# A change to a kernel

A Trainium2 kernel in raw Bass. Each change is traced through the code before it is run; then its result is given, and at the end why.

## The inputs

From the reference program:

~~~python
kernel_name = 'mk_decoder_preln_d1_seqx_r4_3c2e36'
~~~

The reference program's inputs, by name, type and shape:

~~~text
x: float32 [8, 256, 512]
ctx_2048: float32 [8, 256, 512]
mask_BxSx4224_bf0: bool [8, 256, 1056]
L0_attn_w_qkv: float32 [512, 1536]
L0_attn_w_out: float32 [512, 512]
L0_xattn_wq: float32 [512, 512]
L0_xattn_wk: float32 [512, 512]
L0_xattn_wv: float32 [512, 512]
L0_xattn_wo: float32 [512, 512]
L0_ffn_wg: float32 [512, 8]
L0_ffn_W: float32 [8, 512, 512]
L0_ffn_b: float32 [8, 512]
~~~

## The kernel

This version passes the check below. Parts that the changes do not touch are left out, as marked.

~~~python
from contextlib import ExitStack
import concourse.bass as bass
from concourse import mybir
F32 = mybir.dt.float32
F32R = mybir.dt.float32r
BF16 = mybir.dt.bfloat16
I32 = mybir.dt.int32
U32 = mybir.dt.uint32
ALU = mybir.AluOpType
ACT = mybir.ActivationFunctionType
AX = mybir.AxisListType
P = 128
B, S, D = 8, 256, 512
DC = D // P
TB = S // P
NT = B * TB
H, HD = 16, 32
HG = P // HD
G = H // HG
E = 8
STAGED = 3
EPS = 1e-5
NEG = -1e10
BIG = 3e38
def free_ap(ap, offset, dims):
    return bass.AP(tensor=ap.tensor, offset=ap.offset + offset, ap=[list(ap.ap[0])] + dims)
def wait(engine, semaphore, value):
    if not isinstance(value, int) or value > 0:
        engine.wait_ge(semaphore, value)
def batch_rows(tensor, b):
    rows = tensor[b * S:(b + 1) * S, :] if isinstance(b, int) else tensor[bass.ds(b * S, S), :]
    return rows.rearrange("(t p) n -> p t n", p=P)
def three_pass(pe_matmul, out, lhs, rhs, first=True, last=True):
    (lh, ll), (rh, rl) = lhs, rhs
    steps = [(a, b) for a, b in zip(lh, rh)] + [(a, b) for a, b in zip(lh, rl)] + [(a, b) for a, b in zip(ll, rh)]
    for i, (a, b) in enumerate(steps):
        ins = pe_matmul(out, a, b, start=first and i == 0, stop=last and i == len(steps) - 1)
    return ins
def self_attention(nc, ident, x, w_qkv, w_out, x1, xin, xr, x1_out, x1_last_out, x1_first_in,
                   stage, stage_in, next_weights):
    scale = float(HD) ** -0.5
    GH = G // 2
    HEAD_IN = 16 * 3
    NPROB, NPT, NREST = 4, 8, 4
    with ExitStack() as cx:
        sb = lambda n, s, d=F32: cx.enter_context(nc.sbuf_tensor(n, s, d))
        ps = lambda n, s: cx.enter_context(nc.psum_tensor(n, s, F32))
        sem = lambda n: cx.enter_context(nc.semaphore(n))
        w_hi, w_lo = sb("wqkv_hi", [P, DC, 3 * D], F32R), sb("wqkv_lo", [P, DC, 3 * D], F32R)
        wo_hi, wo_lo = sb("wout_hi", [P, DC, D], F32R), sb("wout_lo", [P, DC, D], F32R)
        stats, mv = sb("a_stats", [P, TB, 6]), sb("a_mv", [P, TB, 2])
        veps, rstd, expo = sb("a_veps", [P, TB]), sb("a_rstd", [P, TB]), sb("a_expo", [P, TB])
        xn = sb("a_xn", [P, TB, D])
        xt_hi, xt_lo = sb("a_xt_hi", [P, DC, S], F32R), sb("a_xt_lo", [P, DC, S], F32R)
        qk = sb("qk", [P, 2, 4, GH, S], F32R)
        v_part = [sb(f"v_part{i}", [P, TB, D], BF16) for i in range(3)]
        v_rest = sb("v_rest", [P, TB, D // 2])
        mask = sb("mask", [P, 2 * P])
        nmax = sb("nmax", [P, H, TB])
        prob = sb("prob", [P, NPROB, 3 * P])
        rsum, rinv8 = sb("rsum", [P, G, TB, HG]), sb("rinv8", [P, G, TB, HG])
        rinv = sb("rinv", [P, TB, HG, HD])
        r_sb = o_sb = rinv[:].rearrange("p q j d -> p (q j d)")
        pt_part = [sb(f"pt_part{i}", [P, NPT, 3 * P], BF16) for i in range(3)]
        pt_rest = sb("pt_rest", [P, NREST, 3 * P])
        ot_hi, ot_lo = sb("ot_hi", [P, G, S], F32R), sb("ot_lo", [P, G, S], F32R)
        with ExitStack() as early:
            raw = early.enter_context(nc.sbuf_tensor("a_raw", [P, 4, DC, D], F32))
        stack = sb("stack", [3 * HD, 2, HG, 2, GH, S], F32R)
        job_ps = [ps(f"a_job{i}", [P, D]) for i in range(2)]
        s_ps = [ps(f"a_s{i}", [P, TB, S]) for i in range(2)]
        t_ps = [ps(f"a_t{i}", [P, 4 * P]) for i in range(2)]
        o_ps = [ps(f"a_o{i}", [P, 2, S]) for i in range(2)]
        x0_in, x_in, xr_in = sem("a_x0_in"), sem("a_x_in"), sem("a_xr_in")
        w_in = [sem(f"a_w_in{i}") for i in range(4)]
        consts, tick, tick_sp, tick_pool = sem("a_consts"), sem("a_tick"), sem("a_tick_sp"), sem("a_tick_pool")
        w_split_hi, w_split, wo_split = sem("w_split_hi"), sem("w_split"), sem("wo_split")
        ln_dve, ln_rstd, xn_ready = sem("a_ln_dve"), sem("a_ln_rstd"), sem("a_xn_ready")
        job_done, job_hi, job_ev = sem("a_job_done"), sem("a_job_hi"), sem("a_job_ev")
        stacked = [[sem(f"stacked_{half}_{j}") for j in range(HG)] for half in range(2)]
        s_done, mx_done, ex_done = sem("s_done"), sem("mx_done"), sem("ex_done")
        rinv8_done, rinv_done, t_done = sem("rinv8_done"), sem("rinv_done"), sem("t_done")
        pt_hi_done, pt_rest_done = sem("pt_hi_done"), sem("pt_rest_done")
        pt_mid_done, pt_done = sem("pt_mid_done"), sem("pt_done")
        v_mid_done, v_done = sem("v_mid_done"), sem("v_done")
        av_done, r_done, rs_done = sem("av_done"), sem("r_done"), sem("rs_done")
        on_done, ot_hi_done, ot_done = sem("on_done"), sem("ot_hi_done"), sem("ot_done")
        SLOTS = {0: ["q3"], 2: ["k3"], 4: ["w0"], 5: ["w1", "X0"], 6: ["X1"], 7: ["y0"], 8: ["y1"], 9: ["q0"], 10: ["k0"],
                 11: ["q1", "k1"], 12: ["u0"], 13: ["u1"], 14: ["q2"], 15: ["k2"]}
        OWN, LATE = ("q3", "k3", "w0", "w1"), ("y0", "y1")
        ORDER = [j for s in sorted(SLOTS) for j in SLOTS[s]]
        PROLOGUE = ["X0", "X1", "q0", "k0", "q1", "k1", "q2", "k2", "u0", "u1"]
        assert sorted(PROLOGUE) == sorted(j for j in ORDER if j not in OWN + LATE)
        JOBS, HI_JOBS = len(ORDER), len(ORDER) - len(LATE)
        assert JOBS % 2 == 0
        T_LAG, LO_LAG, RINV_LAG, AV_LAG, R_LAG, ON_LAG, OT_LAG = 2, 3, 3, 5, 5, 6, 7
        LO_JOB_LAG = 1
        PASSES = ((0, 0), (1, 0), (0, 1), (1, 1), (2, 0), (0, 2))
        EPILOGUE_SLOTS = 10
        SPLIT_AT = {"X0": 0, "q0": 1, "q2": 2}
        def w_part(w, i):
            return w[:, :, i * D:(i + 1) * D]
        def has(j, n):
            if not isinstance(n, int):
                return True
            return n >= 1 if j in LATE else n < B if j in OWN else n < B - 1
        def number(j, n):
            return [i for i in ORDER if has(i, n)].index(j)
        def job_at(j, n):
            if not isinstance(n, int):
                return len(PROLOGUE) - len(LATE) + n * JOBS + number(j, n)
            if n < 0:
                return PROLOGUE.index(j)
            return len(PROLOGUE) + sum(has(i, m) for m in range(n) for i in ORDER) + number(j, n)
        def hi_at(j, n):
            if isinstance(n, int) and n < 0:
                return PROLOGUE.index(j)
            order = [i for i in ORDER if has(i, n) and i not in LATE]
            return len(PROLOGUE) + n * HI_JOBS + order.index(j)
        def bank(j, n):
            return job_ps[(job_at(j, n) if isinstance(n, int) else len(PROLOGUE) - len(LATE) + number(j, n)) % 2]
        def jobs_of(slot, n):
            return [j for j in SLOTS.get(slot, []) if has(j, n)]
        def head_at(slot, lag, n):
            t = slot - lag
            if isinstance(n, int) and (n < 1 if t < 0 else n >= B):
                return None
            return t % H if t < H else None
        def group_at(slot, lag, n):
            a = head_at(slot, lag, n)
            return a // HG if a is not None and a % HG == HG - 1 else None
        def groups_before(slot, lag, n):
            return n * G + (slot - lag) // HG
        V_JOBS = 2 * TB
        def v_at(j, n):
            return TB + n * V_JOBS + int(j[1]) + (0 if j[0] == "w" else TB)
        def pe_job(j, n, tensor=nc.tensor):
            b, i = bank(j, n), int(j[1])
            toks = slice(i * P, (i + 1) * P)
            chunks = range(DC)
            if j[0] == "X":
                for c in chunks:
                    m = tensor.transpose(b[:, c * P:(c + 1) * P], xn[:, i, c * P:(c + 1) * P], ident[:])
            elif j[0] in "uw":
                o = 2 * D + (0 if j[0] == "u" else D // 2)
                cols = slice(o, o + D // 2)
                m = three_pass(tensor.matmul, b[:, 0:D // 2],
                               ([xt_hi[:, c, toks] for c in chunks], [xt_lo[:, c, toks] for c in chunks]),
                               ([w_hi[:, c, cols] for c in chunks], [w_lo[:, c, cols] for c in chunks]))
            elif j[0] == "y":
                m = three_pass(tensor.matmul, b[:, :],
                               ([ot_hi[:, c, toks] for c in chunks], [ot_lo[:, c, toks] for c in chunks]),
                               ([wo_hi[:, c, :] for c in chunks], [wo_lo[:, c, :] for c in chunks]))
            else:
                o = (0 if j[0] == "q" else D) + i * P
                m = three_pass(tensor.matmul, b[:, 0:S],
                               ([w_hi[:, c, o:o + P] for c in chunks], [w_lo[:, c, o:o + P] for c in chunks]),
                               ([xt_hi[:, c, :] for c in chunks], [xt_lo[:, c, :] for c in chunks]))
            m.then_inc(job_done, 1)
        def v_half(j):
            return slice(0, D // 2) if j[0] == "u" else slice(D // 2, D)
        def parts_of(j, n):
            b, i = bank(j, n), int(j[1])
            if j[0] == "X":
                cols = slice(i * P, (i + 1) * P)
                return [(xt_hi[:, :, cols], xt_lo[:, :, cols], b[:, :].rearrange("p (c n) -> p c n", c=DC))]
            if j[0] in "uw":
                half = v_half(j)
                return [(v_part[0][:, i, half], v_rest[:, i, :], b[:, 0:D // 2])]
            w = 0 if j[0] == "q" else 2
            at = lambda part: qk[:, i // GH, w + part, i % GH, :]
            return [(at(0), at(1), b[:, 0:S])]
        block = cx.enter_context(nc.Block())
        @block.sync
        def _(sp):
            sp.dma_start(xin[:], batch_rows(x, 0)).then_inc(x0_in, 16)
            for i, w in enumerate([w_qkv[:, j * D:(j + 1) * D] for j in range(3)] + [w_out]):
                sp.dma_start(raw[:, i, :, :], w.rearrange("(c p) n -> p c n", p=P)).then_inc(w_in[i], 16)
            for i, w in enumerate(next_weights):
                sp.dma_start(stage[i][:], w.rearrange("(c p) n -> p c n", p=P)).then_inc(stage_in[i], 16)
            def stack_half(half):
                for j in range(HG):
                    for r, parts in enumerate((slice(0, 3, 2), slice(1, 3), slice(0, 4, 3))):
                        dst = stack[HD * r:HD * (r + 1), half, j, :, :, :].bitcast(F32)
                        src = qk[HD * j:HD * (j + 1), half, parts, :, :].bitcast(F32)
                        sp.dma_start(dst.rearrange("p w g s -> p w (g s)"),
                                     src.rearrange("p w g s -> p w (g s)")).then_inc(stacked[half][j], 16)
            def batch(n):
                wait(sp, job_ev, job_at("k3", n) + 1)
                sp.sem_inc(tick_sp, 1)
                if isinstance(n, int) and n == 0:
                    sp.wait_ge(w_split, 3)
                    sp.wait_ge(wo_split, 2)
                wait(sp, s_done, n * H)
                stack_half(1)
                if not isinstance(n, int) or n < B - 2:
                    sp.wait_ge(xn_ready, (n + 2) * TB)
                    sp.dma_start(xin[:], batch_rows(x, n + 2)).then_inc(x_in, 16)
                elif n == B - 1:
                    sp.wait_ge(x1_out, 16)
                    sp.dma_start(xin[:], batch_rows(x1, 0)).then_inc(x1_first_in, 16)
                if not isinstance(n, int) or n > 0:
                    sp.wait_ge(job_ev, job_at("y1", n) + 1)
                    sp.dma_start(batch_rows(x1, n - 1), xr[:]).then_inc(x1_out, 16)
                    sp.wait_ge(x1_out, n * 16)
                    sp.dma_start(xr[:], batch_rows(x, n)).then_inc(xr_in, 16)
                if has("k1", n):
                    wait(sp, job_ev, job_at("k1", n) + 1)
                    sp.sem_inc(tick_sp, 1)
                    wait(sp, s_done, n * H + H // 2)
                    stack_half(0)
            sp.wait_ge(xn_ready, TB)
            sp.dma_start(xin[:], batch_rows(x, 1)).then_inc(x_in, 16)
            sp.dma_start(xr[:], batch_rows(x, 0)).then_inc(xr_in, 16)
            wait(sp, job_ev, job_at("k1", -1) + 1)
            sp.wait_ge(w_split, 2)
            stack_half(0)
            batch(0)
            with sp.Fori(1, B - 2) as n:
                batch(n)
            batch(B - 2)
            batch(B - 1)
            sp.wait_ge(job_ev, job_at("y1", B) + 1)
            sp.dma_start(batch_rows(x1, B - 1), xr[:]).then_inc(x1_last_out, 16)
        @block.gpsimd
        def _(pool):
            nc.gpsimd.memset(ident[:], 0.0).then_inc(consts, 1)
            nc.gpsimd.memset(mask[:], 0.0).then_inc(consts, 1)
            nc.gpsimd.memset(expo[:], -0.5).then_inc(consts, 1)
            pool.wait_ge(consts, 3)
            nc.gpsimd.affine_select(out=ident[:], in_=ident[:], compare_op=ALU.not_equal, fill=1.0, base=0,
                                    pattern=[[-1, P]], channel_multiplier=1).then_inc(consts, 1)
            nc.gpsimd.affine_select(out=mask[:, P:], in_=mask[:, P:], compare_op=ALU.is_ge, fill=NEG, base=0,
                                    pattern=[[-1, P]], channel_multiplier=1).then_inc(consts, 1)
            def next_rstd(k):
                pool.wait_ge(ln_dve, k * 5 + 5)
                nc.gpsimd.tensor_tensor(rstd[:], veps[:], expo[:], ALU.pow).then_inc(ln_rstd, 1)
            def v_lower_parts(j, n):
                i, half, before = int(j[1]), v_half(j), v_at(j, n)
                pool.wait_ge(job_ev, job_at(j, n) + 1)
                pool.sem_inc(tick_pool, 1)
                nc.gpsimd.tensor_copy(v_part[1][:, i, half], v_rest[:, i, :]).then_inc(v_mid_done, 1)
                pool.wait_ge(v_mid_done, before + 1)
                nc.gpsimd.tensor_tensor(v_part[2][:, i, half], v_rest[:, i, :], v_part[1][:, i, half],
                                        ALU.subtract).then_inc(v_done, 1)
            def slot(n, h):
                if h == 1 and head_at(h, 0, n) is not None and (not isinstance(n, int) or n < B - 1):
                    next_rstd(n + 1)
                t = head_at(h, LO_LAG, n)
                if t is not None:
                    pool.wait_ge(pt_rest_done, n * H + h - LO_LAG + 1)
                    pool.sem_inc(tick_pool, 1)
                    rest = pt_rest[:, t % NREST, :]
                    nc.gpsimd.tensor_copy(pt_part[1][:, t % NPT, :], rest).then_inc(pt_mid_done, 1)
                    pool.wait_ge(pt_mid_done, n * H + h - LO_LAG + 1)
                    nc.gpsimd.tensor_tensor(pt_part[2][:, t % NPT, :], rest, pt_part[1][:, t % NPT, :],
                                            ALU.subtract).then_inc(pt_done, 1)
                before = h - LO_JOB_LAG
                for j in jobs_of(before, n) if before >= 0 else jobs_of(H + before, n - 1 if isinstance(n, int) else n):
                    of = n if before >= 0 else n - 1
                    if j[0] in "uw" and not (isinstance(of, int) and of < 0):
                        v_lower_parts(j, of)
            next_rstd(0)
            pool.wait_ge(w_in[3], 16)
            nc.gpsimd.tensor_copy(wo_hi[:], raw[:, 3, :, :]).then_inc(wo_split, 1)
            pool.wait_ge(wo_split, 1)
            nc.gpsimd.tensor_tensor(wo_lo[:], raw[:, 3, :, :], wo_hi[:].bitcast(F32), ALU.subtract).then_inc(wo_split, 1)
            for j in PROLOGUE:
                if j[0] == "u":
                    v_lower_parts(j, -1)
            for h in range(H):
                slot(0, h)
            with pool.Fori(1, B - 1) as n:
                for h in range(H):
                    slot(n, h)
            for h in range(H):
                slot(B - 1, h)
            for h in range(EPILOGUE_SLOTS):
                slot(B, h)
        CONSTS = 5
        @block.scalar
        def _(act):
            def evac(j, n):
                act.wait_ge(job_done, job_at(j, n) + 1)
                if j in ("q0", "q2"):
                    for s in stacked["q0 q2".split().index(j)]:
                        wait(act, s, (n + 1) * HEAD_IN)
                if j == "u0":
                    wait(act, av_done, n * G + GH if not isinstance(n, int) or n >= 0 else 0)
                if j == "w0":
                    wait(act, av_done, n * G)
                pieces = parts_of(j, n)
                for i, (hi, _, src) in enumerate(pieces):
                    e = nc.scalar.copy(hi, src)
                e.then_inc(job_hi, 1)
            for j in PROLOGUE:
                if j in SPLIT_AT:
                    i = SPLIT_AT[j]
                    act.wait_ge(w_in[i], 16)
                    nc.scalar.copy(w_part(w_hi, i), raw[:, i, :, :]).then_inc(w_split_hi, 1)
                if j == "u0":
                    act.wait_ge(consts, CONSTS)
                evac(j, -1)
            def slot(n, h):
                e = head_at(h, 0, n)
                if e is not None:
                    g, j = divmod(e, HG)
                    act.wait_ge(mx_done, n * H + h + 1)
                    for q, cols in ((0, slice(0, P)), (1, slice(P, 3 * P))):
                        a = nc.scalar.activation(prob[:, e % NPROB, cols], prob[:, e % NPROB, cols], ACT.Exp, scale=-1.0,
                                                 bias=nmax[:, e, q:q + 1], accum_out=rsum[:, g, q, j:j + 1])
                    a.then_inc(ex_done, 1)
                for j in jobs_of(h, n):
                    if j not in LATE:
                        evac(j, n)
                t = head_at(h, T_LAG, n)
                if t is not None:
                    act.wait_ge(t_done, n * H + h - T_LAG + 1)
                    wait(act, av_done, groups_before(h, T_LAG + NPT, n) + 1)
                    nc.scalar.copy(pt_part[0][:, t % NPT, :], t_ps[t % 2][:, 0:3 * P]).then_inc(pt_hi_done, 1)
                g = group_at(h, R_LAG, n)
                if g is not None:
                    act.wait_ge(r_done, groups_before(h, R_LAG, n) + 1)
                    nc.scalar.copy(r_sb, o_ps[g % 2][:, 1, :]).then_inc(rs_done, 1)
                g = group_at(h, ON_LAG, n)
                if g is not None:
                    if g == 0 and not (isinstance(n, int) and n < 1):
                        act.wait_ge(job_done, job_at("y1", n) + 1)
                    act.wait_ge(on_done, groups_before(h, ON_LAG, n) + 1)
                    nc.scalar.copy(ot_hi[:, g, :], o_sb).then_inc(ot_hi_done, 1)
            for h in range(H):
                slot(0, h)
            with act.Fori(1, B - 1) as n:
                for h in range(H):
                    slot(n, h)
            for h in range(H):
                slot(B - 1, h)
            for h in range(EPILOGUE_SLOTS):
                slot(B, h)
        @block.tensor
        def _(pe):
            def job(j, n):
                if j == "X0":
                    pe.wait_ge(xn_ready, (n + 2) * TB)
                if j == "q0":
                    pe.wait_ge(job_ev, job_at("X1", n) + 1)
                if j == "y0":
                    pe.wait_ge(ot_done, n * G)
                wait(pe, job_ev, job_at(j, n) - 1)
                pe_job(j, n)
            pe.wait_ge(consts, 4)
            for j in PROLOGUE:
                if j in ("q0", "k0", "u0"):
                    pe.wait_ge(w_split, "qku".index(j[0]) + 1)
                job(j, -1)
            def slot(n, h):
                s = head_at(h, 0, n)
                if s is not None:
                    g, j = divmod(s, HG)
                    if s % (H // 2) < HG:
                        pe.wait_ge(stacked[g // GH][j], (n + 1) * HEAD_IN)
                    wait(pe, mx_done, n * H + h - 1)
                    for q in range(TB):
                        m = nc.tensor.matmul(s_ps[s % 2][:, q, :], stack[:, g // GH, j, 0, g % GH, q * P:(q + 1) * P],
                                             stack[:, g // GH, j, 1, g % GH, :], start=True, stop=True)
                    m.then_inc(s_done, 1)
                g = group_at(h, AV_LAG, n)
                if g is not None:
                    heads_by_values(g, h, n)
                for j in jobs_of(h, n):
                    job(j, n)
                t = head_at(h, T_LAG, n)
                if t is not None:
                    pe.wait_ge(ex_done, n * H + h - T_LAG + 1)
                    wait(pe, pt_rest_done, n * H + h - T_LAG - 1)
                    for o, cols in ((0, slice(2 * P, 3 * P)), (P, slice(0, P)), (2 * P, slice(P, 2 * P))):
                        m = nc.tensor.transpose(t_ps[t % 2][:, o:o + P], prob[:, t % NPROB, cols], ident[:])
                    m.then_inc(t_done, 1)
            def heads_by_values(g, h, n):
# ... lines 380 to 387 left out
                for a, z in PASSES:
                    for k, seen, cols in ((0, slice(0, S), slice(P, 3 * P)), (1, slice(P, S), slice(0, P))):
                        for j in range(HG):
                            at = (g * HG + j) * HD
                            m = nc.tensor.matmul(o_ps[g % 2][j * HD:(j + 1) * HD, 0, seen], v_part[a][:, k, at:at + HD],
                                                 pt_part[z][:, (g * HG + j) % NPT, cols],
                                                 start=(a, z, k) == (0, 0, 0), stop=(a, z, k) == (*last, 1))
                m.then_inc(av_done, 1)
                pe.wait_ge(rinv_done, before + 1)
                for q in range(TB):
                    m = nc.tensor.matmul(o_ps[g % 2][:, 1, q * P:(q + 1) * P],
                                         rinv[:, q, :, :].rearrange("p j d -> p (j d)"), ident[:],
                                         start=True, stop=True)
                m.then_inc(r_done, 1)
            for h in range(H):
# ... lines 403 to 412 left out
        def _(dve):
# ... lines 414 to 427 left out
            def norm_apply(k):
                dve.wait_ge(ln_rstd, k + 1)
                for t in range(TB):
                    nc.vector.tensor_scalar(xn[:, t, :], xin[:, t, :], mv[:, t, 0:1], rstd[:, t:t + 1],
                                            ALU.subtract, ALU.mult).then_inc(xn_ready, 1)
            def evac(j, n):
                dve.wait_ge(job_hi, hi_at(j, n) + 1)
                if j[0] in "uw":
                    wait(dve, v_done, v_at(j, n) - 1)
                for hi, lo, src in parts_of(j, n):
                    hi = hi.bitcast(F32) if hi.dtype == F32R else hi
                    m = nc.vector.tensor_tensor(lo, src, hi, ALU.subtract)
                m.then_inc(job_ev, 1)
            norm_stats(0)
            norm_apply(0)
# ... lines 443 to 451 left out
            def slot(n, h):
                before = h - LO_JOB_LAG
                for j in jobs_of(before, n) if before >= 0 else jobs_of(H + before, n - 1 if isinstance(n, int) else n):
# ... lines 455 to 457 left out
                    if j in LATE:
                        dve.wait_ge(job_done, job_at(j, of) + 1)
                        dve.wait_ge(xr_in, 16 * of)
                        xt = xr[:, int(j[1]), :]
                        nc.vector.tensor_tensor(xt, bank(j, of)[:, :], xt, ALU.add).then_inc(job_ev, 1)
                    else:
                        evac(j, of)
# ... lines 465 to 476 left out
                if t is not None:
                    dve.wait_ge(pt_hi_done, n * H + h - LO_LAG + 1)
                    wait(dve, pt_done, n * H + h - LO_LAG + 1 - NREST)
                    nc.vector.tensor_tensor(pt_rest[:, t % NREST, :], t_ps[t % 2][:, 0:3 * P],
                                            pt_part[0][:, t % NPT, :], ALU.subtract).then_inc(pt_rest_done, 1)
                g = group_at(h, ON_LAG, n)
                if g is not None:
# ... lines 484 to 513 left out
class Routing:
    SLOTS_OF = B * S
    ROWS = E * SLOTS_OF + (E + 3) * P
    STEPS = 9
    def __init__(self, nc, cx):
        sb = lambda n, s, d=F32: cx.enter_context(nc.sbuf_tensor("r_" + n, s, d))
        sem = lambda n: cx.enter_context(nc.semaphore("r_" + n))
        self.table = nc.dram_tensor("slots", [self.ROWS, 2], I32).ap()
# ... lines 522 to 526 left out
        self.before, self.ones = sb("before", [P, P], BF16), sb("ones", [P, P], BF16)
# ... lines 528 to 531 left out
        self.ranks_ps = cx.enter_context(nc.psum_tensor("r_ranks", [P, TB + 1, E], F32))
# ... lines 533 to 536 left out
    CONSTS = 8
# ... lines 538 to 569 left out
    def exponentials(self, nc, act, n):
        act.wait_ge(self.diff_done, n + 1)
        nc.scalar.activation(self.ex[:], self.diff[:], ACT.Exp).then_inc(self.ex_done, 1)
    def count(self, nc, pe, n):
        pe.wait_ge(self.onehot_done, n + 1)
        out, oh = self.ranks_ps, self.onehot
        nc.tensor.matmul(out[:, 0, :], self.before[:], oh[:, 0, :], start=True, stop=True)
        for t in range(TB):
            nc.tensor.matmul(out[:, t + 1, :], self.ones[:], oh[:, 0, :], start=True, stop=False)
            m = nc.tensor.matmul(out[:, t + 1, :], (self.before if t + 1 < TB else self.ones)[:], oh[:, 1, :],
                                 start=False, stop=True)
        m.then_inc(self.ranks_done, 1)
    assert TB == 2
    def place_tokens(self, nc, dve, n):
        done = n * self.STEPS
        dve.wait_ge(self.ranks_done, n + 1)
        nc.vector.tensor_tensor(self.place[:], self.ranks_ps[:, 0:TB, :], free_ap(self.next[:], 0, [[0, TB], [1, E]]),
                                ALU.add).then_inc(self.step, 1)
        dve.wait_ge(self.step, done + 6)
        nc.vector.tensor_tensor(self.place[:], self.place[:], self.onehot[:], ALU.mult).then_inc(self.step, 1)
        nc.vector.tensor_tensor(self.next[:], self.next[:], self.ranks_ps[:, TB, :], ALU.add).then_inc(self.step, 1)
        dve.wait_ge(self.step, done + 8)
        nc.vector.tensor_reduce(self.slot[:], self.place[:], AX.X, ALU.add).then_inc(self.step, 1)
        dve.wait_ge(self.step, done + 9)
        nc.vector.tensor_copy(self.slot_i[:], self.slot[:]).then_inc(self.slot_done, 1)
    def store_entries(self, nc, pool, tick, n):
        pool.wait_ge(self.gate_done, n + 1)
        pool.wait_ge(self.slot_done, n + 1)
        pool.sem_inc(tick, 1)
        for t in range(TB):
            pool.indirect_dma_start(self.table, bass.IndirectOffsetOnAxis(ap=self.slot_i[:, t:t + 1], axis=0),
                                    self.entry[:, t, :], None).then_inc(self.entries_in, 16)
    def next_tokens(self, nc, pool, tick, n):
        pool.wait_ge(self.entries_in, (n + 1) * 16 * TB)
        pool.sem_inc(tick, 1)
        nc.gpsimd.tensor_scalar(self.token[:], self.token[:], float(S), None, ALU.add).then_inc(self.consts, 1)
        pool.wait_ge(self.consts, n + self.CONSTS + 1)
        pool.sem_inc(tick, 1)
        nc.gpsimd.tensor_copy(self.entry[:, :, 0], self.token[:]).then_inc(self.token_done, 1)
class ExpertWeights:
    ON_POOL = (1, 2, 4, 5, 6)
    def __init__(self, nc, cx, stage, loaded):
        sb = lambda n: cx.enter_context(nc.sbuf_tensor(n, [P, DC, E * D], F32R))
        sem = lambda n: cx.enter_context(nc.semaphore("e_" + n))
        self.hi, self.lo, self.stage, self.loaded = sb("w_hi"), sb("w_lo"), stage, loaded
        self.hi_done = sem("hi_done")
        self.split = [sem(f"split{i}") for i in range(STAGED)]
    def place(self, e, start=0, stop=D):
        return [t[:, :, e * D + start:e * D + stop] for t in (self.hi, self.lo)]
    def load(self, sp, w, e):
        wait(sp, self.split[e % STAGED], e // STAGED)
        sp.dma_start(self.stage[e % STAGED][:], w[e].rearrange("(c p) n -> p c n", p=P))\
            .then_inc(self.loaded[e % STAGED], 16)
    def high(self, nc, act, e):
        act.wait_ge(self.loaded[e % STAGED], 16 * (e // STAGED + 1))
        nc.scalar.copy(self.place(e)[0], self.stage[e % STAGED][:]).then_inc(self.hi_done, 1)
    def low(self, engine, e):
        hi, lo = self.place(e)
        engine.wait_ge(self.hi_done, e + 1)
        engine.tensor_tensor(lo, self.stage[e % STAGED][:], hi.bitcast(F32), ALU.subtract)\
            .then_inc(self.split[e % STAGED], 1)
    def all_split(self, engine):
        for i in range(STAGED):
            engine.wait_ge(self.split[i], len(range(i, E, STAGED)))
def cross_attention(nc, ident, routing, x1, x1_out, x1_last_out, x1_first_in, ctx, ctx_t, wv, wo, wg,
                    x2n, x2n_out, xin, xr, x2_sb, xn3_sb, bias, bias_sb, bias_in, stage, stage_in, w, experts):
    scale = float(D) ** -0.5
    RING = 7
    KEYS = 2 * S
    KC = KEYS // P
    with ExitStack() as cx:
        sb = lambda n, s, d=F32: cx.enter_context(nc.sbuf_tensor("b_" + n, s, d))
        sem = lambda n: cx.enter_context(nc.semaphore("b_" + n))
        raw = stage + [bias_sb[:, 0:DC * D].rearrange("p (c n) -> p c n", c=DC)]
        PLACES = {"q": 0, "k": 1, "v": 2, "o": 6}
# ... lines 645 to 663 left out
        ring = [cx.enter_context(nc.psum_tensor(f"b_bank{i}", [P, D], F32)) for i in range(RING)]
# ... lines 665 to 670 left out
        ln3_dve, ln3_rstd, xn3_ready = sem("ln3_dve"), sem("ln3_rstd"), sem("xn3_ready")
        job_done, job_hi, job_ev = sem("job_done"), sem("job_hi"), sem("job_ev")
        c_hi, c_split = sem("c_hi"), sem("c_split")
        ct_hi, ct_split = sem("ct_hi"), sem("ct_split")
        w_hi, w_split, wv_split, wo_split = sem("w_hi"), sem("w_split"), sem("wv_split"), sem("wo_split")
        max_done, mx_done, ex_done, rinv_done = sem("max_done"), sem("mx_done"), sem("ex_done"), sem("rinv_done")
        ORDER = ("X0 X1 s0 s1 q0 q1 p0 p1 q2 q3 o0 o1 o2 o3 k0 y0 y1 k1 k2 k3 v0 Y0 Y1 v1 l0 l1").split()
        FRONT = "Xqkv"
        LAST = [j for j in ORDER if j[0] not in FRONT]
        PROLOGUE = "X0 X1 q0 q1 q2 q3 k0 k1 k2 k3 v0 v1".split()
        ev_jobs = lambda js: [j for j in js if j[0] != "s"]
        hi_jobs = lambda js: [j for j in js if j[0] not in "syYl"]
        def order(n):
            return ORDER if not isinstance(n, int) or n < B - 1 else LAST
        def count(j, n, kind):
            if isinstance(n, int) and n < 0:
                return kind(PROLOGUE).index(j)
            return len(kind(PROLOGUE)) + n * len(kind(ORDER)) + kind(order(n)).index(j)
# ... lines 689 to 691 left out
        def has_routing(n):
            return not isinstance(n, int) or n > 0
        def route_after(n):
            return "q3" if order(n) is ORDER else "p1"
        def jobs_in(n):
            return PROLOGUE if isinstance(n, int) and n < 0 else order(n)
        def bank(j, n):
            return ring[jobs_in(n).index(j) % RING]
        def w_piece(w, i):
            return w[:, :, i * P:(i + 1) * P]
        def parts_of(j, n):
            b, i = bank(j, n), int(j[-1])
            toks = slice(i * P, (i + 1) * P)
            chunked = b[:, :].rearrange("p (c n) -> p c n", c=DC)
            return {"X": lambda: (xt_hi[:, :, toks], xt_lo[:, :, toks], chunked),
                    "q": lambda: (qt_hi[:, i, :], qt_lo[:, i, :], b[:, 0:S]),
                    "k": lambda: (kt_hi[:, i, S:], kt_lo[:, i, S:], b[:, 0:S]),
                    "v": lambda: (v_hi[:, TB + i, :], v_lo[:, TB + i, :], b[:, :]),
                    "p": lambda: (pt_hi[:, 2 * i:2 * i + 2, :], pt_lo[:, 2 * i:2 * i + 2, :],
                                  b[:, :].rearrange("p (c n) -> p c n", c=2)),
                    "o": lambda: (ot_hi[:, i, :], ot_lo[:, i, :], b[:, 0:S])}[j[0]]()
        block = cx.enter_context(nc.Block())
        @block.sync
        def _(sp):
# ... lines 716 to 740 left out
            def batch(n, more, load):
# ... lines 742 to 748 left out
                if not more:
                    for e in range(STAGED, E - 1):
                        experts.load(sp, w, e)
                sp.wait_ge(job_ev, ev_at("y1", n))
                sp.dma_start(batch_rows(x2n[:, 0:D], n), x2_sb[:]).then_inc(x2_out, 16)
                if more:
                    sp.dma_start(xr[:], batch_rows(x1, n + 1)).then_inc(xr_in, 16)
                sp.wait_ge(xn3_ready, (n + 1) * TB)
                sp.dma_start(batch_rows(x2n[:, D:], n), xn3_sb[:]).then_inc(xn3_out, 16)
            batch(0, True, True)
            with sp.Fori(1, B - 2) as n:
                batch(n, True, True)
            batch(B - 2, True, False)
            batch(B - 1, False, False)
            experts.load(sp, w, E - 1)
# ... lines 764 to 767 left out
            def rstd_ln2(k):
                pool.wait_ge(ln_dve, k * 5 + 5)
                nc.gpsimd.tensor_tensor(rstd[:, 0, :], veps[:, 0, :], expo[:], ALU.pow).then_inc(ln_rstd, 1)
            def rstd_ln3(k):
                pool.wait_ge(ln3_dve, k * 5 + 5)
                nc.gpsimd.tensor_tensor(rstd[:, 1, :], veps[:, 1, :], expo[:], ALU.pow).then_inc(ln3_rstd, 1)
# ... lines 774 to 808 left out
            def hi_part(j, n):
                act.wait_ge(job_done, done_at(j, n))
                hi, _, src = parts_of(j, n)
                nc.scalar.copy(hi, src).then_inc(job_hi, 1)
            def ctx_hi(k):
                act.wait_ge(c_in, 16 * (k + 1))
                nc.scalar.copy(v_hi[:, 0:TB, :], cin[:]).then_inc(c_hi, 1)
            def ctx_t_hi(k):
                act.wait_ge(ct_in, 16 * (k + 1))
                nc.scalar.copy(kt_hi[:, :, 0:S], cin_t[:]).then_inc(ct_hi, 1)
            def w_hi_part(i):
                name, piece = "qk"[i // DC], i % DC
                if piece == 0:
                    act.wait_ge(w_in[i // DC], 16)
                nc.scalar.copy(w_piece(wt_hi[name], piece), w_piece(raw[i // DC], piece)).then_inc(w_hi, 1)
# ... lines 824 to 863 left out
        def _(pe):
            def wait_bank(j, n):
# ... lines 866 to 876 left out
                else:
                    pe.wait_ge(job_ev, ev_at(last, of))
            def job(j, n):
                wait_bank(j, n)
# ... lines 881 to 892 left out
                elif j[0] in "qk":
                    if j == "q0":
                        pe.wait_ge(job_ev, ev_at("X1", n))
                    if isinstance(n, int) and n < 0:
                        pe.wait_ge(w_split, "qk".index(j[0]) * DC + i + 1)
# ... lines 898 to 906 left out
                elif j[0] == "s":
                    if i == 0:
                        pe.wait_ge(job_ev, ev_at("k3", n - 1))
                        pe.wait_ge(ct_split, n + 1)
                    m = three_pass(nc.tensor.matmul, b[:, :],
# ... lines 912 to 919 left out
                elif j[0] == "o":
                    if i == 0:
                        pe.wait_ge(job_ev, ev_at("p1", n))
                        pe.wait_ge(c_split, n + 1)
                    keys = range(KC)
# ... lines 925 to 927 left out
                elif j[0] == "y":
                    if i == 0:
                        pe.wait_ge(job_ev, ev_at("o3", n))
                    m = three_pass(nc.tensor.matmul, b[:, :],
                                   ([ot_hi[:, c, toks] for c in chunks], [ot_lo[:, c, toks] for c in chunks]),
                                   ([wt_hi["o"][:, c, :] for c in chunks], [wt_lo["o"][:, c, :] for c in chunks]))
                else:
                    if i == 0:
                        pe.wait_ge(job_ev, ev_at("Y1", n))
                    for c in chunks:
                        m = nc.tensor.matmul(b[:, 0:E], xt3[:, c, toks], wg_sb[:, c, :], start=c == 0, stop=c == DC - 1)
# ... lines 939 to 944 left out
            def batch(n):
                for j in order(n):
                    job(j, n)
                    if j == ("o3" if order(n) is ORDER else "o1") and has_routing(n):
                        routing.count(nc, pe, n - 1)
# ... lines 950 to 954 left out
        def _(dve):
            def norm_stats(which, k, src, done):
                for t in range(TB):
                    nc.vector.bn_stats(stats[:, which, t, :], src[:, t, :]).then_inc(done, 1)
                for t in range(TB):
                    dve.wait_ge(done, k * 5 + 1 + t)
                    dve.sem_inc(tick, 1)
                    nc.vector.bn_aggr(mv[:, which, t, :], stats[:, which, t, :]).then_inc(done, 1)
                dve.wait_ge(done, k * 5 + 4)
                nc.vector.tensor_scalar(veps[:, which, :], mv[:, which, :, 1], EPS, None, ALU.add).then_inc(done, 1)
            def norm_apply(which, dst, src, ready):
                for t in range(TB):
                    nc.vector.tensor_scalar(dst[:, t, :], src[:, t, :], mv[:, which, t, 0:1], rstd[:, which, t:t + 1],
                                            ALU.subtract, ALU.mult).then_inc(ready, 1)
            def ln2_stats(k):
                if isinstance(k, int) and k == 0:
                    dve.wait_ge(x1_first_in, 16)
                else:
                    dve.wait_ge(x_in, k * 16)
                dve.sem_inc(tick, 1)
                norm_stats(0, k, xin, ln_dve)
            def ln2_apply(k):
                dve.wait_ge(ln_rstd, k + 1)
                norm_apply(0, xn, xin, xn_ready)
            def lo_part(j, n):
                dve.wait_ge(job_hi, hi_at(j, n))
                hi, lo, src = parts_of(j, n)
                nc.vector.tensor_tensor(lo, src, hi.bitcast(F32), ALU.subtract).then_inc(job_ev, 1)
            def ctx_lo(k):
                dve.wait_ge(c_hi, k + 1)
                nc.vector.tensor_tensor(v_lo[:, 0:TB, :], cin[:], v_hi[:, 0:TB, :].bitcast(F32),
                                        ALU.subtract).then_inc(c_split, 1)
            def ctx_t_lo(k):
                dve.wait_ge(ct_hi, k + 1)
                nc.vector.tensor_tensor(kt_lo[:, :, 0:S], cin_t[:], kt_hi[:, :, 0:S].bitcast(F32),
                                        ALU.subtract).then_inc(ct_split, 1)
            def w_lo_part(i):
                name, piece = "qk"[i // DC], i % DC
                dve.wait_ge(w_hi, i + 1)
                nc.vector.tensor_tensor(w_piece(wt_lo[name], piece), w_piece(raw[i // DC], piece),
                                        w_piece(wt_hi[name], piece).bitcast(F32), ALU.subtract).then_inc(w_split, 1)
# ... lines 996 to 1014 left out
            def batch(n):
                for j in order(n):
# ... lines 1017 to 1024 left out
                    elif j[0] == "y":
# ... lines 1026 to 1031 left out
                        nc.vector.scalar_tensor_tensor(x2_sb[:, i, :], bank(j, n)[:, :], rinv[:, i:i + 1], xr[:, i, :],
                                                       ALU.mult, ALU.add).then_inc(job_ev, 1)
                    elif j[0] == "Y":
                        dve.wait_ge(job_done, done_at(j, n))
                        nc.vector.tensor_copy(xt3[:, :, int(j[1]) * P:(int(j[1]) + 1) * P],
                                              bank(j, n)[:, :].rearrange("p (c n) -> p c n", c=DC)).then_inc(job_ev, 1)
                    elif j[0] == "l":
                        dve.wait_ge(job_done, done_at(j, n))
                        nc.vector.tensor_copy(routing.logits[:, int(j[1]), :], bank(j, n)[:, 0:E]).then_inc(job_ev, 1)
                    else:
                        lo_part(j, n)
                    if j == route_after(n) and has_routing(n):
                        dve.wait_ge(job_ev, ev_at("l1", n - 1))
                        dve.sem_inc(tick, 1)
                        routing.choose(nc, dve, n - 1)
# ... lines 1047 to 1056 left out
                    if j == "y1":
                        dve.wait_ge(job_ev, ev_at("y1", n))
                        dve.sem_inc(tick, 1)
                        norm_stats(1, n, x2_sb, ln3_dve)
# ... lines 1061 to 1073 left out
def mixture_of_experts(nc, ident, routing, x2n, x2n_out, w, bias_sb, bias_in, out, stage, experts):
    N = B * S
    BLOCKS = NT + E - 1
    AHEAD = 4
    BEHIND = 5
    RX = 6
    FIRST = 5
    YB = 3
    RING = 7
# ... lines 1083 to 1085 left out
    with ExitStack() as cx:
        sb = lambda n, s, d=F32: cx.enter_context(nc.sbuf_tensor("c_" + n, s, d))
        sem = lambda n: cx.enter_context(nc.semaphore("c_" + n))
# ... lines 1089 to 1104 left out
        ring = [cx.enter_context(nc.psum_tensor(f"c_bank{i}", [P, D], F32)) for i in range(RING)]
# ... lines 1106 to 1115 left out
        CONSTS = 9
        def rows(k, columns):
            place, part = divmod(k % RX, RX // STAGED)
            first_column = part * 2 * D
            return stage[(E + place) % STAGED][:].rearrange("p c n -> p (c n)")[:, first_column + columns.start:
                                                                               first_column + columns.stop]
        def blocks_loop(engine, step):
            for k in range(FIRST):
                step(0, k)
            with engine.Fori(0, (BLOCKS - FIRST) // RX) as i:
                for k in range(FIRST, FIRST + RX):
                    step(i, k)
        def number_of(i, k):
            return i * RX + k
        def turn(i, k):
            return i + k // RX
        def column(t, i, k, c):
            return t[:, k, c:c + 1] if isinstance(i, int) else t[:, bass.ds(i * RX + k, 1), c]
        @block.sync
        def _(sp):
            def entries(i, k):
                m = number_of(i, k)
                if k >= RX:
                    sp.wait_ge(tab_in[k % RX], 16 * turn(i, k))
                row = sp.value_load(at_i[0:1, m:m + 1] if isinstance(m, int) else at_i[0:1, bass.ds(m, 1)],
                                    min_val=0, max_val=Routing.ROWS - P)
                place = tab[:, m, :] if isinstance(m, int) else tab[:, bass.ds(m, 1), :].rearrange("p o c -> p (o c)")
                sp.dma_start(place, routing.table[bass.ds(row, P), :]).then_inc(tab_in[k % RX], 16)
# ... lines 1144 to 1184 left out
            def scatter(i, k):
                m = number_of(i, k)
                pool.wait_ge(fin_done, m + 1)
                pool.wait_ge(scatter_no_done, m + 1)
                pool.sem_inc(tick_pool, 1)
                pool.indirect_dma_start(out, bass.IndirectOffsetOnAxis(ap=scatter_no[:, k % RX, :], axis=0),
                                        y_sb[:, k % YB, :], None, bounds_check=N - 1, oob_is_err=False)\
                    .then_inc(out_done[k % RX], 16)
            def step(i, k):
                gather(i, k)
                if k >= BEHIND:
                    scatter(i, k - BEHIND)
# ... lines 1197 to 1204 left out
            def gather_numbers(i, k):
                act.wait_ge(tab_in[k % RX], (turn(i, k) + 1) * 16)
                act.sem_inc(tick_act, 1)
                nc.scalar.copy(gather_no[:, k % RX, :], column(tab, i, k, 0)).then_inc(gather_no_done, 1)
            def scatter_numbers(i, k):
                nc.scalar.copy(scatter_no[:, k % RX, :], column(tab, i, k, 0)).then_inc(scatter_no_done, 1)
            def step(i, k):
                m = number_of(i, k)
                act.wait_ge(t_done, m + 1)
                nc.scalar.copy(xt_hi[:, k % 2, :], t_ps[k % 2][:, :]).then_inc(xt_hi_done, 1)
                gather_numbers(i, k + AHEAD)
                if k >= 1:
                    scatter_numbers(i, k - 1)
# ... lines 1218 to 1224 left out
            def transposes(i, k):
                m = number_of(i, k)
                pe.wait_ge(rows_in[k % RX], (turn(i, k) + 1) * 16)
                if k >= 2:
                    pe.wait_ge(xt_done, m - 1)
                for c in range(DC):
                    t = nc.tensor.transpose(t_ps[k % 2][:, c * P:(c + 1) * P],
                                            rows(k, slice(D + c * P, D + (c + 1) * P)), ident[:])
                t.then_inc(t_done, 1)
# ... lines 1234 to 1246 left out
            def step(i, k):
                transposes(i, k)
                if k >= 1:
                    product(i, k - 1)
# ... lines 1251 to 1255 left out
            def then(instruction):
                steps[0] += 1
                instruction.then_inc(route, 1)
                dve.wait_ge(route, steps[0])
# ... lines 1260 to 1294 left out
            def step(i, k):
                m = number_of(i, k)
                dve.wait_ge(xt_hi_done, m + 1)
                nc.vector.tensor_tensor(xt_lo[:, k % 2, :], t_ps[k % 2][:, :], xt_hi[:, k % 2, :].bitcast(F32),
                                        ALU.subtract).then_inc(xt_done, 1)
                if k >= 1:
                    finish(i, k - 1)
            blocks_loop(dve, step)
            finish(0, BLOCKS - 1)
def program(nc, x, ctx, ctx_t, w_qkv, w_out, wq, wk, wv, wo, wg, w, bias, out):
    with ExitStack() as cx:
        ident = cx.enter_context(nc.sbuf_tensor("ident", [P, P], F32))
        x1 = nc.dram_tensor("x1", [B * S, D], F32).ap()
        x2n = nc.dram_tensor("x2n", [B * S, 2 * D], F32).ap()
        stage_tensor = lambda i: cx.enter_context(nc.sbuf_tensor(f"stage{i}", [P, DC, D], F32))
        stage = [stage_tensor(0), stage_tensor(1)]
        sem = lambda n: cx.enter_context(nc.semaphore(n))
        x1_out, x1_last_out, x2n_out = sem("x1_out"), sem("x1_last_out"), (sem("x2_out"), sem("xn3_out"))
        rows_tensor = lambda n: cx.enter_context(nc.sbuf_tensor(n, [P, TB, D], F32))
        xin, xr = rows_tensor("xin"), rows_tensor("xr")
        x1_first_in = sem("x1_first_in")
        stage_in = [cx.enter_context(nc.semaphore(f"stage_in{i}")) for i in range(STAGED)]
        loaded = [cx.enter_context(nc.semaphore(f"expert_in{i}")) for i in range(STAGED)]
# ... lines 1318 to 1321 left out
        bias_sb, bias_in = cx.enter_context(nc.sbuf_tensor("bias_sb", [P, E * D], F32)), sem("bias_in")
# ... lines 1323 to 1327 left out
def kernel(x, ctx_2048, mask_BxSx4224_bf0, L0_attn_w_qkv, L0_attn_w_out, L0_xattn_wq, L0_xattn_wk, L0_xattn_wv,
# ... lines 1329 to 1340 left out
    args = [nc.dram_tensor(n, a.shape, mybir.dt.from_np(a.dtype), kind="ExternalInput").ap()
            for n, a in arrays.items()]
    out = nc.dram_tensor("result", [B * S, D], F32, kind="ExternalOutput").ap()
# ... lines 1344 to 1347 left out
~~~

## The check

Each version is built for the chip and then run in the instruction-level simulator with its race detector on. The run must end, and the outputs must be finite and agree with the reference within bounds. A version can fail by a data race, a semaphore race, a deadlock, NaN or inf, wrong values, a read of memory that it has not written, or a refusal by the build. The simulator fills memory that was never written with NaN and refuses most reads of bytes that still belong to an earlier tile.

## Change 1, to the kernel above

~~~diff
--- before.py
+++ after.py
@@ -83,6 +83,7 @@
         pt_hi_done, pt_rest_done = sem("pt_hi_done"), sem("pt_rest_done")
         pt_mid_done, pt_done = sem("pt_mid_done"), sem("pt_done")
         v_mid_done, v_done = sem("v_mid_done"), sem("v_done")
+        dtt = sem("dtt")
         av_done, r_done, rs_done = sem("av_done"), sem("r_done"), sem("rs_done")
         on_done, ot_hi_done, ot_done = sem("on_done"), sem("ot_hi_done"), sem("ot_done")
         SLOTS = {0: ["q3"], 2: ["k3"], 4: ["w0"], 5: ["w1", "X0"], 6: ["X1"], 7: ["y0"], 8: ["y1"], 9: ["q0"], 10: ["k0"],
@@ -176,6 +177,10 @@
             sp.dma_start(xin[:], batch_rows(x, 0)).then_inc(x0_in, 16)
             for i, w in enumerate([w_qkv[:, j * D:(j + 1) * D] for j in range(3)] + [w_out]):
                 sp.dma_start(raw[:, i, :, :], w.rearrange("(c p) n -> p c n", p=P)).then_inc(w_in[i], 16)
+            sp.wait_ge(job_ev, 12)
+            sp.dma_start(pt_part[0][:, 0, 0:P], v_part[0][:, 0, 0:P], transpose=True).then_inc(dtt, 16)
+            sp.dma_start(pt_part[0][:, 1:3, 0:P], v_part[0][:, 0, 0:2*P], transpose=True).then_inc(dtt, 16)
+            sp.wait_ge(dtt, 32)
             for i, w in enumerate(next_weights):
                 sp.dma_start(stage[i][:], w.rearrange("(c p) n -> p c n", p=P)).then_inc(stage_in[i], 16)
             def stack_half(half):
~~~

### Trace

1. The diff, in order.
 - Hunk 1 adds a semaphore named "dtt", a new name that nothing else uses.
 - Hunk 2, in `self_attention`'s sync block, sits after the four `raw` loads and before the `next_weights` loads. It adds `sp.wait_ge(job_ev, 12)`, a transposing DMA from `v_part[0][:, 0, 0:P]` to `pt_part[0][:, 0, 0:P]`, another from `v_part[0][:, 0, 0:2*P]` to `pt_part[0][:, 1:3, 0:P]`, and `sp.wait_ge(dtt, 32)`.

2. Operands. Both tensors are BF16 in SBUF on 128 partitions, and the issuer is SP. The Trainium skill's DMA page allows the plain DMA transpose only from the HWDGE engines, into SBUF, with 2-byte data, partitions a multiple of 16 and 32-byte alignment. A `pt_part` slot is 384 × 2 = 768 bytes, a multiple of 32. The first pair is [128,128] to [128,128]. The second is [128,256] to [128,2,128], with 32768 elements on each side. Whether the builder accepts that folded shape is not settled by the printed lines; no printed rule is broken.

3. Who wrote the source? `v_part[0][:, 0, 0:256]` is the "u" half of token tile 0, written by ScalarE's `evac("u0", -1)`. DVE follows it through `job_hi` and then adds to `job_ev`. u0 is PROLOGUE index 8, so `job_ev >= 9` covers this write. A threshold of 12 therefore covers the source if it can be reached.

4. What does 12 mean? PROLOGUE has ten entries: X0 X1 q0 k0 q1 k1 q2 k2 u0 u1. They bring `job_ev` to 10. For n = 0, `job_at` gives 10 + 0 + `number(j, 0)`. ORDER begins q3, k3, w0. OWN jobs exist for n < 8, so q3 is number 0 and k3 is number 1. Value 11 is q3's evacuation and value 12 is k3's. The new wait needs both own jobs of batch 0.

5. Can the prologue reach 10 without further SP work? X0 waits `xn_ready >= 2`, fed from the first `xin` load. The weight splits wait on `w_in`, whose loads precede the new wait. In ScalarE's evac, q0 and q2 wait for (n+1)*48 = 0, so `wait` emits nothing. u0's `av_done` wait is also 0. DVE's prologue loop is left out, but these ten jobs are its printed source of increments; nothing printed there makes k3.

6. What must PE do before q3? In `slot(0, 0)`, `head_at(0, 0, 0)` is 0, giving g = 0 and j = 0. Since `s % (H // 2) < HG`, PE executes `pe.wait_ge(stacked[g // GH][j], (n + 1) * HEAD_IN)`, meaning `stacked[0][0] >= 48`. Only after that and the two score matmuls does the slot reach `for j in jobs_of(h, n): job(j, n)`, where q3 stands. k3 comes two slots later, after the analogous waits on `stacked[0][1]` and `stacked[0][2]`.

7. Who raises `stacked[0][0]`? Only `stack_half(0)` in SP: three DMAs per j, each adding 16, total 48. Its first call follows `wait(sp, job_ev, job_at("k1", -1) + 1)`, which is 5 + 1 = 6. In the original program order the call needs just prologue progress. Now it comes behind `sp.wait_ge(job_ev, 12)` on the same instruction stream.

8. Could another route lift `job_ev` to 12? DVE's `evac("q3", 0)` waits `job_hi >= hi_at("q3", 0) + 1` = 11. ScalarE's evac of q3 waits `job_done >= 11`, and PE's `pe_job` for q3 supplies that increment. PE cannot pass step 6. LATE jobs y0 and y1 exist only for n >= 1. No bypass is printed, so the cycle is SP `job_ev >= 12` → DVE/ScalarE → PE q3/k3 → `stacked[0][0] >= 48` → SP `stack_half(0)`.

9. Middle and last trips: for n = 1 and later the loops never begin, because SP has not entered `batch(0)` and PE stays in `slot(0, 0)`. The `xin` load of batch 1 is also behind the wait.

10. Would the transposes race if they issued? ScalarE writes `pt_part[0]` slot 0 after `t_done >= 1`, at slot 2, and printed lines show no wait on `dtt` by ScalarE or PE. That exposure is real on paper, but the DMAs sit behind the blocked wait and never issue. Both come from one SP stream, so two transposing streams are not in question either.

11. Weighing: the cyclic wait is met on every schedule and before either transpose or any stack copy. The overlap on `pt_part[0]` is unreachable, and a builder refusal of the second DMA's folded shape is only possible. The forecast is a hang, with `job_ev` at no more than 10 against a wait for 12.

Verdict before the run: it deadlocks (chance of passing: 2 in 100).

### Result

The version deadlocked.

~~~text
DeadlockException: Deadlock detected!
simulate(): machine quiescent with 50 timeline(s) still parked — deadlock:
  core 0 I-1265: parked on SemWait { wait: SyncWait { sync_type: semaphore, id: 131, ant_name: Some("stacked_0_0"), wait_mode: sem_ge_imm, wait_value: Some(48), wait_reg: None }, receive_overhead_ns: 29 }
  core 0 I-276: parked on SemW
~~~

## Trying a fix

Steps 4 to 8 found this fault: the message's stacked_0_0 wait for 48 is PE's at `slot(0, 0)`, fed only by SP's `stack_half(0)`, behind the wait for 12. The rest is cut. The source needs u0 alone, so a threshold of 9 suffices.

~~~diff
--- before.py
+++ after.py
@@ -178,5 +178,5 @@
             for i, w in enumerate([w_qkv[:, j * D:(j + 1) * D] for j in range(3)] + [w_out]):
                 sp.dma_start(raw[:, i, :, :], w.rearrange("(c p) n -> p c n", p=P)).then_inc(w_in[i], 16)
-            sp.wait_ge(job_ev, 12)
+            sp.wait_ge(job_ev, job_at("u0", -1) + 1)
             sp.dma_start(pt_part[0][:, 0, 0:P], v_part[0][:, 0, 0:P], transpose=True).then_inc(dtt, 16)
             sp.dma_start(pt_part[0][:, 1:3, 0:P], v_part[0][:, 0, 0:2*P], transpose=True).then_inc(dtt, 16)
~~~

The ninth increment needs only prologue work whose loads SP issued earlier, so SP reaches both transposes and then `stack_half(0)`. `sp.wait_ge(dtt, 32)` stands before the stack copies, so the first scores, and through `t_done` ScalarE's writes to `pt_part[0]`, follow the transposes. The next u0 write waits on `av_done`. Left-out prologue lines of DVE and the untried folded transpose remain the risks, both modest. Chance of passing: 86 in 100.

The patched version passed the check.

The run confirms that nine prologue evacuations are reachable without a stack copy, and that the build and the simulator accept both transposes; the patched version was not run on a chip. The patch cures the fault and keeps the whole change. The price is the change's own: the `next_weights` loads and `stack_half(0)` still start behind u0 and `sp.wait_ge(dtt, 32)`.

## Why change 1 failed

The deciding rule comes from the code: a wait must be reachable from increments that do not depend on what follows it in its own stream. Before the change, SP reached `stack_half(0)` after `job_ev` 6 and `w_split` 2, both met by prologue work. A chip would hang too (not run), as the Trainium skill's debugging page lists unsatisfiable semaphore waits among the causes of kernel hangs.

The trace in hindsight. The trace's forecast of a hang was right, and steps 4, 6 and 7 decide it.

Step 10 is false in "That exposure is real on paper". `sp.wait_ge(dtt, 32)` stands before `stack_half(0)`, and PE waits for `stacked[0][0]` in `slot(0, 0)` before it reaches the work of slot 2 that raises `t_done`. ScalarE's first write of `pt_part[0]` waits for that `t_done`, so both transposes are ordered before it. The patched version has the same order and showed no race.

Step 2's doubt about the folded shape is settled for the build and simulator by the patched version. Step 5 rests partly on DVE's left-out prologue lines; the run shows that 9 is reached, and the count of 10 comes from PROLOGUE.

To carry over. When a wait on a running job counter is inserted into an engine's stream, name the job that supplies the last increment and check that it needs nothing issued later in that stream.
